# A change to a kernel

A Trainium2 kernel in Tile for eight cores. Each change is traced through the code before it is run; then its result is given, and at the end why.

## The inputs

From the reference program:

~~~python
kernel_name = 'mk_early_fusion_d1_tok_img768_r4_0e612b'
~~~

The reference program's inputs, by name, type and shape, before any split over the cores:

~~~text
x: bfloat16 [32, 3, 224, 224]
txt: bfloat16 [32, 77, 192]
L0_tok_W: bfloat16 [192, 3, 16, 16]
L0_tok_b: bfloat16 [192]
L0_attn_dw_w: bfloat16 [192, 1, 9]
L0_attn_pw_w: bfloat16 [12, 16, 16]
L0_attn_pw_b: bfloat16 [192]
L0_attn_ak_w: bfloat16 [12, 9, 16]
L0_attn_ak_b: bfloat16 [108]
L0_attn_pt_w: bfloat16 [192, 192]
L0_attn_pt_b: bfloat16 [192]
L0_ffn_Wg: bfloat16 [192, 8]
L0_ffn_W1: bfloat16 [8, 192, 1024]
L0_ffn_W2: bfloat16 [8, 512, 192]
~~~

## The kernel

This version passes the check below. Parts that the changes do not touch are left out, as marked.

~~~python
import numpy as np
import ml_dtypes
import concourse.bass as bass
import concourse.tile as tile
from concourse import mybir
from concourse.libnrt import PhysicalAddress
from concourse.replica_groups import get_dma_mask_from_physical
from concourse.libnrt import logical_to_physical_core_id
BF = mybir.dt.bfloat16
F32 = mybir.dt.float32
U32 = mybir.dt.uint32
I32 = mybir.dt.int32
ALU = mybir.AluOpType
ACTF = mybir.ActivationFunctionType
AX = mybir.AxisListType
NB = 4
L = 333
D = 192
T = 111
NT = 3
H = 12
KK = 9
IPG = 16
E = 8
HF = 512
CAP = int(1.2 * 32 * L / E)
REG = 768
CH = 256
RW = 196
BIG = 1 << 20
W = 400
def input_shard_spec():
    c = ("core_a", "core_b", "hbm")
    return {"x": (c, None, None, None), "txt": (c, None, None)}
def _hilbert(p):
    n = 1 << p
    pts = np.zeros((n * n, 2), dtype=np.int32)
# ... lines 38 to 53 left out
def _consts():
# ... lines 55 to 69 left out
    ut = np.zeros((128, 256), np.float32)
# ... lines 71 to 90 left out
    io = np.tile(np.arange(8, dtype=np.float32), (128, 1))
    z = np.zeros((128, 3 * 384), np.float32)
    z[0:98] = c["pm"]
    a = np.concatenate([si, mk, io], axis=1)
    b2 = np.concatenate([z, ut, val], axis=1)
    return (np.ascontiguousarray(a).astype(ml_dtypes.bfloat16),
            np.ascontiguousarray(b2).astype(ml_dtypes.bfloat16))
class Plan:
    HOP = 0.15
    EPS = 0.15
    def __init__(self, slots):
        self.free = {}
        self.slots = {k: [0.0] * n for k, n in slots.items()}
        self.done = {}
    def start(self, it):
        op = it["next"]
        if op[0] == "wait":
            if any(k not in self.done for k in op[1]):
                return None
            return max([it["t"]] + [self.done[k] for k in op[1]])
        if op[0] == "acq":
            h = sorted(self.slots[op[1]])
            return None if len(h) < op[2] else max(it["t"], h[op[2] - 1])
        return max(it["t"] + self.HOP, self.free.get(op[0], 0.0))
    def step(self, it):
        t = self.start(it)
        op = it["next"]
        if op[0] == "acq":
            self.slots[op[1]] = sorted(self.slots[op[1]])[op[2]:]
        elif op[0] != "wait":
            t += op[1]
            self.free[op[0]] = t
        it["t"] = t
        self.pull(it)
    def pull(self, it):
        while True:
            op = it["next"] = next(it["g"], None)
            if op is not None and op[0] == "rel":
                self.slots[op[1]] += [it["t"]] * op[2]
            elif op is not None and op[0] == "done":
                self.done[op[1]] = it["t"] + (op[2] if len(op) > 2 else 0.0)
            else:
                return
    def run(self, gens):
        live = []
        for pr, g in gens:
            it = {"g": g, "t": 0.0, "pr": pr}
            self.pull(it)
            live.append(it)
        while True:
            live = [it for it in live if it["next"] is not None]
            if not live:
                return
            c = [(self.start(it), it["pr"], i) for i, it in enumerate(live)]
            c = [x for x in c if x[0] is not None]
            t0 = min(x[0] for x in c)
            i = min((x for x in c if x[0] <= t0 + self.EPS), key=lambda x: (x[1], x[0]))[2]
            self.step(live[i])
def kernel(tc: tile.TileContext, ins: dict, outs: list) -> None:
# ... lines 150 to 152 left out
    V, A, G, P, S = nc.vector, nc.scalar, nc.gpsimd, nc.tensor, nc.sync
# ... lines 154 to 166 left out
    er = np.tile(np.arange(8, dtype=np.float32) * REG, (128, 1))
    dr_er = nc.inline_tensor(er, name="cst_er")
    xd = [nc.dram_tensor(f"xd{q}", [E * REG, RW], BF) for q in range(2)]
    yd = [nc.dram_tensor(f"yd{q}", [2 * L * 2, 192], BF) for q in range(2)]
    import contextlib
    with contextlib.ExitStack() as es:
        cp = es.enter_context(tc.sbuf_pool(name="consts", bufs=1))
        wk = es.enter_context(tc.sbuf_pool(name="work", bufs=3))
        sk = es.enter_context(tc.sbuf_pool(name="small", bufs=4))
        pk = es.enter_context(tc.sbuf_pool(name="prod", bufs=4))
        fk = es.enter_context(tc.sbuf_pool(name="ffn", bufs=3))
        f4 = es.enter_context(tc.sbuf_pool(name="ffn4", bufs=4))
        xk = es.enter_context(tc.sbuf_pool(name="slots", bufs=6))
        pmm = es.enter_context(tc.psum_pool(name="pmm", bufs=4))
        ptp = es.enter_context(tc.psum_pool(name="ptp", bufs=2))
        pff = es.enter_context(tc.psum_pool(name="pff", bufs=2))
        def ct(name, shape, dt=BF):
            return cp.tile(shape, dt, name=name)
        big = ct("big", [128, 8 * NB * NT * 192])
        RV = big[:].rearrange("p (r f) -> p r f", r=8)
        X = [big[:, b * 3136:(b + 1) * 3136].rearrange("p (h w) -> p h w", h=14) for b in range(NB)]
        Wn = big[:, 12544:14080].rearrange("p (c f) -> p c f", c=2)
        Wp = big[:, 14080:15616].rearrange("p (c j o) -> p c j o", c=2, j=8)
        WT = big[0:96, 16128:18176].rearrange("p (j o) -> p j o", j=8)
        xin = ins["x"]
        csa = ct("csa", [128, 152 + 36 + 8])
        A.dma_start(csa[:], dr_a[:])
        si, mk, io8 = csa[:, 0:152], csa[:, 152:188], csa[:, 188:196]
        ident = si[:, 8:136]
        wv = ins["L0_tok_W"].rearrange("o c y x -> o (c y x)")
        A.dma_start(Wn[:, 0, :], wv[0:128, :])
        A.dma_start(Wn[:, 1, :], wv[64:192, :])
        def load_x(b, sh, eng):
            for c in range(3):
                eng.dma_start(X[b][48 * sh + c * 16:48 * sh + c * 16 + 16, :, 0:224 - 8 * sh],
                              xin[b, c].rearrange("(ph py) w -> py ph w", py=16)[:, :, 8 * sh:224])
        def shift_x(b):
            flat = big[:, b * 3136:(b + 1) * 3136]
            S.dma_start(flat[48:96, 0:3128], flat[0:48, 8:3136])
# ... lines 206 to 214 left out
        ut = csb[:, 1152:1408]
# ... lines 216 to 222 left out
        with nc.allow_non_contiguous_dma(reason="small"):
# ... lines 224 to 243 left out
        with nc.allow_non_contiguous_dma(reason="small"):
# ... lines 245 to 259 left out
        WG = ct("WG", [128, 2, 8])
# ... lines 261 to 266 left out
        for c in range(2):
            for h in range(2):
                tp = ptp.tile([128, 1024], BF, name="tp")
# ... lines 270 to 272 left out
        HB = [ct(f"HB{b}", [128, NT, 192]) for b in range(NB)]
        XT0 = [ct(f"XT0_{b}", [128, W]) for b in range(NB)]
        XT1 = [ct(f"XT1_{q}", [128, W]) for q in range(NB // 2)]
        XN = [ct(f"XN{b}", [128, 640]) for b in range(NB)]
        H2 = HB
        XK = [ct(f"XK{b}", [128, NT, 2, RW]) for b in range(NB)]
        for t_ in (*XT0, *XT1):
            V.memset(t_[:, 0:4], 0.0)
            V.memset(t_[:, 388:W], 0.0)
        for t_ in XN:
# ... lines 283 to 286 left out
        OSB = ct("OSB", [128, NB, NT, 192])
        mh = ct("mh", [128, NT], F32)
        V.memset(mh[:], -0.5)
        TT = NB * NT
        OH = ct("OH", [128, TT, 16])
        WW = ct("WW", [128, TT, 2], F32)
        PS = ct("PS", [128, TT, 16], F32)
        DS = ct("DS", [128, TT, 2], U32)
        W1 = ct("W1", [128, E, 2, 1024])
        G.memset(W1[0:64, :, 1, :], 0.0)
        W2 = ct("W2", [128, E, 4, 192])
        for e in range(E):
            S.dma_start(W1[:, e, 0, :], ins["L0_ffn_W1"][e, 0:128, :])
            S.dma_start(W1[64:128, e, 1, :], ins["L0_ffn_W1"][e, 128:192, :])
            S.dma_start(W2[:, e, :, :], ins["L0_ffn_W2"][e].rearrange("(j p) d -> p j d", p=128))
        xz = ct("xz", [128, 3, RW])
        G.memset(xz[:], 0.0)
        G.memset(xz[:, :, 192:194].bitcast(I32), BIG)
        for q in range(2):
            S.dma_start(xd[q][:, :].rearrange("(p i r) w -> p i (r w)", i=16, r=3),
                        xz[:].rearrange("p r w -> p (r w)").unsqueeze(1).to_broadcast([128, 16, 3 * RW]))
        def layernorm(src, out_, nm):
            yield "DVE", 1.2
            st = sk.tile([128, NT, 6], F32, name="st" + nm)
            mv = sk.tile([128, NT, 2], F32, name="mv" + nm)
            for t in range(NT):
                V.bn_stats(st[:, t, :], src[:, t, :])
                V.bn_aggr(mv[:, t, :], st[:, t, :])
            rs = sk.tile([128, NT], F32, name="rs" + nm)
            rv = sk.tile([128, NT], F32, name="rv" + nm)
            V.tensor_scalar(rv[:], mv[:, :, 1], 1e-5, None, ALU.add)
            yield "POOL", 0.85
            G.tensor_tensor(rs[:], rv[:], mh[:], ALU.pow)
            yield "DVE", 0.1
            nb = sk.tile([128, NT], F32, name="nb" + nm)
            V.scalar_tensor_tensor(nb[:], mv[:, :, 0], -1.0, rs[:], ALU.mult, ALU.mult)
            yield "ACT", 1.3
            for t in range(NT):
                A.activation(out_(t), src[:, t, :], ACTF.Identity, bias=nb[:, t:t + 1], scale=rs[:, t:t + 1])
        def three():
            x0 = pmm.tile([128, 2, 256], F32, name="mm")
            x1 = pmm.tile([128, 2, 256], F32, name="mm")
            r = [x0[:, 0, 0:192], x0[:, 1, 0:192], x1[:, 0, 0:192]]
            return tuple(r) + (x0[:, :, 0:192],)
        def evac3(dst, src):
            A.copy(dst[:, 0:2], src[3])
            A.copy(dst[:, 2], src[2])
        def front(b):
            yT = wk.tile([128, 2, 196], BF, name="yT")
            yield "wait", [f"x{b}"]
            yield "acq", "ff", 1
            yield "PE", 2.4
            yps = pff.tile([128, 512], F32, name="ff")
            xv = X[b][0:96].rearrange("p h (w j) -> p j h w", j=16)
            for c in range(2):
                for j in range(8):
                    P.matmul(yps[:, c * 196:(c + 1) * 196], lhsT=WT[:, j, c * 128:(c + 1) * 128], rhs=xv[:, j, :, :],
                             start=(j == 0), stop=(j == 7))
            yield "ACT", 0.6
            for c in range(2):
                A.activation(yT[:, c, :], yps[:, c * 196:(c + 1) * 196], ACTF.Identity, bias=tokbf[:, c:c + 1])
            yield "rel", "ff", 1
            yield "acq", "tp", 1
            yield "PE", 0.45
            tp = ptp.tile([128, 1024], BF, name="tp")
            tpv = tp[0:98, 0:384].rearrange("p (a d) -> p a d", a=2)
            for a in range(2):
                P.transpose(tpv[:, a, 0:128], yT[:, 0, a * 98:(a + 1) * 98], ident)
                P.transpose(tpv[:, a, 64:192], yT[:, 1, a * 98:(a + 1) * 98], ident)
            yb = wk.tile([98, 2, 192], BF, name="yb")
            yield "DVE", 0.3
            V.tensor_copy(yb[:], tpv)
            yield "rel", "tp", 1
            yield "acq", "mm", 2
            yield "PE", 1.4
            hps = three()
            for t in range(NT):
                srcs = [(pm[0:98, a, t * 128:t * 128 + 128], yb[:, a, :]) for a in range(2)]
                srcs.append((pm[0:77, 2, t * 128:t * 128 + 128], txt[:, b, :]))
                for i, (l_, r_) in enumerate(srcs):
                    P.matmul(hps[t], lhsT=l_, rhs=r_, start=(i == 0), stop=(i == len(srcs) - 1))
            yield "ACT", 0.6
            evac3(HB[b], hps)
            yield "rel", "mm", 2
            yield from layernorm(HB[b], lambda t: XN[b][:, t * 192:t * 192 + 192], "1")
            lo = 64 if b % 2 else 128
            qq = 64 * (b % 2)
            for src, dst, r0, r1 in ((0, XT0[b], 0, 128), (lo, XT1[b // 2], qq, qq + 64)):
                yield "acq", "tp", 1
                yield "PE", 0.2
                tp = ptp.tile([128, 1024], BF, name="tp")
                for t in range(NT):
                    P.transpose(tp[:, t * 128:t * 128 + 128], XN[b][:, t * 192 + src:t * 192 + src + 128], ident)
                yield "ACT", 0.38
                A.copy(dst[r0:r1, 4:388].rearrange("c (p t) -> c t p", t=NT),
                       tp[r0:r1, 0:384].rearrange("c (t p) -> c t p", t=NT))
                yield "rel", "tp", 1
            yield "done", f"front{b}"
        CW = ct("CW", [128, 9, 2, 128])
        AK = ct("AK", [128, 3, 108])
        AKB = ct("AKB", [128, 108])
        PTW = ct("PTW", [128, 3, 192])
        PTB = ct("PTB", [128, 192])
# ... lines 390 to 397 left out
        def prep():
            yield "wait", ["small"]
            yield "acq", "tp", 2
            yield "DVE", 0.7
            V.tensor_tensor(bdT[:, 0, :].rearrange("p (h i) -> p h i", i=16),
                            mk[:, 0:12].unsqueeze(2).to_broadcast([128, 12, 16]),
                            pwn[:, 0, :].unsqueeze(1).to_broadcast([128, 12, 16]), ALU.mult)
            V.tensor_tensor(bdT[0:64, 1, :].rearrange("p (h i) -> p h i", i=16),
                            mk[0:64, 12:24].unsqueeze(2).to_broadcast([64, 12, 16]),
                            pwn[0:64, 1, :].unsqueeze(1).to_broadcast([64, 12, 16]), ALU.mult)
            tp = ptp.tile([128, 1024], BF, name="tp")
            P.transpose(tp[:, 0:128], bdT[:, 0, 0:128], ident)
            V.tensor_copy(bd[:, 0, :], tp[:, 0:128])
            for p in range(2):
                tp = ptp.tile([128, 1024], BF, name="tp")
                P.transpose(tp[64 * p:64 * p + 64, 0:64], bdT[0:64, 1, 128:192], ident[0:64, 0:64])
                V.tensor_copy(bd[64 * p:64 * p + 64, 1, 64 * p:64 * p + 64], tp[64 * p:64 * p + 64, 0:64])
            yield "rel", "tp", 2
            yield "DVE", 3.0
            for k in range(9):
                for c in range(2):
                    V.tensor_scalar(CW[:, k, c, :], bd[:, c, :], dwf[:, c, k:k + 1], None, ALU.mult)
            yield "acq", "tp", 2
            yield "DVE", 1.2
            V.tensor_tensor(akT[:].rearrange("p (h i) -> p h i", i=16),
                            mk[0:108, 24:36].unsqueeze(2).to_broadcast([108, 12, 16]),
                            akn[:].unsqueeze(1).to_broadcast([108, 12, 16]), ALU.mult)
            tp = ptp.tile([128, 1024], BF, name="tp")
            P.transpose(tp[:, 0:108], akT[:, 0:128], ident[0:108, 0:108])
            V.tensor_copy(AK[:, 0, :].rearrange("p (k h) -> p k h", h=12),
                          tp[:, 0:108].rearrange("p (h k) -> p k h", k=9))
            for p in range(2):
                tp = ptp.tile([128, 1024], BF, name="tp")
                P.transpose(tp[64 * p:64 * p + 64, 0:108], akT[:, 128:192], ident[0:108, 0:108])
                V.tensor_copy(AK[64 * p:64 * p + 64, 1 + p, :].rearrange("p (k h) -> p k h", h=12),
                              tp[64 * p:64 * p + 64, 0:108].rearrange("p (h k) -> p k h", k=9))
            V.tensor_copy(AKB[0:1, :].rearrange("p (k h) -> p k h", h=12),
                          akbr[:].rearrange("p (h k) -> p k h", k=9))
            yield "DVE", 2.0
            tp = ptp.tile([128, 1024], BF, name="tp")
            P.transpose(tp[:, 0:128], ptn[:, 0, 0:128], ident)
            P.transpose(tp[:, 128:192], ptn[0:64, 1, 0:128], ident[0:64, 0:64])
            V.tensor_copy(PTW[:, 0, :].rearrange("p (d h) -> p d h", h=12),
                          tp[:, 0:192].rearrange("p (h d) -> p d h", d=16))
            for p in range(2):
                tp = ptp.tile([128, 1024], BF, name="tp")
                P.transpose(tp[64 * p:64 * p + 64, 0:128], ptn[:, 0, 128:192], ident)
                P.transpose(tp[64 * p:64 * p + 64, 128:192], ptn[0:64, 1, 128:192], ident[0:64, 0:64])
                V.tensor_copy(PTW[64 * p:64 * p + 64, 1 + p, :].rearrange("p (d h) -> p d h", h=12),
                              tp[64 * p:64 * p + 64, 0:192].rearrange("p (h d) -> p d h", d=16))
            V.tensor_copy(PTB[0:1, :].rearrange("p (d h) -> p d h", h=12),
                          ptbr[:].rearrange("p (h d) -> p d h", d=16))
            yield "rel", "tp", 2
            yield "done", "prep"
        CA = {}
# ... lines 453 to 457 left out
        def conv(q):
            ca = ca_[q] = {}
            yield "wait", [f"front{2 * q}", f"front{2 * q + 1}", "prep"]
            for key, xt in (((0, XT0[2 * q])), ((1, XT0[2 * q + 1])), ((2, XT1[q]))):
                yield "acq", "ff", 1
                yield "PE", 1.6
                cps = pff.tile([128, 512], F32, name="ff")
                c = 1 if key == 2 else 0
                for k in range(9):
                    P.matmul(cps[:, 0:333], lhsT=CW[:, k, c, :], rhs=xt[:, k:k + 333], start=(k == 0), stop=(k == 8))
                ca[key] = CA[(q, key)]
                yield "DVE", 0.5
                V.scalar_tensor_tensor(ca[key][:, :, 0:T].rearrange("c t p -> c p t"),
                                       cps[:, 0:333].rearrange("c (p t) -> c p t", t=NT), pwbf[:, c:c + 1],
                                       xt[:, 4:337].rearrange("c (p t) -> c p t", t=NT), ALU.add, ALU.mult)
                yield "rel", "ff", 1
            yield "done", f"conv{q}"
        def attn(b):
            q, p = b // 2, b % 2
            yield "wait", [f"conv{q}"]
            ca = ca_[q]
            yield "acq", "img", 1
            yield "acq", "mm", 2
            yield "PE", 0.8
            vps = three()
            for t in range(NT):
                ls = slice(4 + t, 4 + t + 382, 3)
                P.matmul(vps[t], lhsT=XT0[b][:, ls], rhs=PTW[:, 0, :], start=True, stop=False)
                P.matmul(vps[t], lhsT=XT1[q][:, ls], rhs=PTW[:, 1 + p, :], start=False, stop=False)
                P.matmul(vps[t], lhsT=val[:, 0:128], rhs=PTB[:], start=False, stop=True)
            vs = wk.tile([128, NT, 192], BF, name="vs")
            yield "ACT", 0.6
            evac3(vs, vps)
            yield "rel", "mm", 2
            yield "acq", "mm", 1
            yield "PE", 0.45
            kps = pmm.tile([128, 512], F32, name="mm")
            for t in range(NT):
                kv = kps[:, t * 108:(t + 1) * 108]
                P.matmul(kv, lhsT=ca[p][:, t, :], rhs=AK[:, 0, :], start=True, stop=False)
                P.matmul(kv, lhsT=ca[2][:, t, :], rhs=AK[:, 1 + p, :], start=False, stop=False)
                P.matmul(kv, lhsT=val[:, 128:256], rhs=AKB[:], start=False, stop=True)
            kview = kps[:, 0:324].rearrange("p (t k h) -> p t k h", k=9, h=12)
            mx = sk.tile([128, NT, 12], F32, name="mx")
            yield "DVE", 0.85
            V.tensor_reduce(mx[:], kps[:, 0:324].rearrange("p (t k h) -> p t h k", k=9, h=12), AX.X, ALU.max)
            ks = wk.tile([128, NT, 9, 12], F32, name="ks")
            V.tensor_tensor(ks[:], kview, mx[:].unsqueeze(2).to_broadcast([128, NT, 9, 12]), ALU.subtract)
            ex = wk.tile([128, NT, 9, 12], BF, name="ex")
            yield "rel", "mm", 1
            yield "ACT", 0.36
            A.activation(ex[:], ks[:], ACTF.Exp)
            yield "DVE", 0.95
            sm = sk.tile([128, NT, 12], F32, name="sm")
            V.tensor_reduce(sm[:], ex[:].rearrange("p t k h -> p t h k"), AX.X, ALU.add)
            rc = sk.tile([128, NT, 12], BF, name="rc")
            with nc.allow_low_precision(reason="softmax weights are bf16"):
                V.reciprocal(rc[:], sm[:])
            wt = wk.tile([128, NT, 9, 12], BF, name="wt")
            V.tensor_tensor(wt[:], ex[:], rc[:].unsqueeze(2).to_broadcast([128, NT, 9, 12]), ALU.mult)
            yield "acq", "mm", 1
            yield "PE", 0.65
            sps = pmm.tile([128, 512], F32, name="mm")
            for k in range(9):
                for t in range(NT):
                    s, u = divmod(t + k - 4, 3)
                    P.matmul(sps[:, (k * 3 + u) * 12:(k * 3 + u) * 12 + 12], lhsT=si[:, 8 - s:136 - s], rhs=wt[:, t, k, :],
                             start=True, stop=True)
            ws = wk.tile([128, 9, NT, 12], BF, name="ws")
            yield "ACT", 0.35
            A.copy(ws[:], sps[:, 0:324].rearrange("p (k t h) -> p k t h", k=9, t=NT))
            yield "rel", "mm", 1
            yield "acq", "mm", 2
            yield "PE", 0.4
            aps = three()
            P.matmul(aps[3], lhsT=ident, rhs=HB[b][:, 0:2, :].rearrange("p t (h d) -> p t d h", d=16), start=True, stop=False)
            P.matmul(aps[2], lhsT=ident, rhs=HB[b][:, 2, :].rearrange("p (h d) -> p d h", d=16), start=True, stop=False)
            last = [max(x for x in range(9) if ((6 - x) % 3 == 2) == w) for w in (False, True)]
            for u in range(NT):
                yield "acq", "pr", 1
                yield "DVE", 0.97
                pr = pk.tile([128, 9, 16, 12], BF, name="pr")
# ... lines 540 to 550 left out
            yield "rel", "img", 1
            yield "rel", "mm", 2
            yield from layernorm(H2[b], lambda t: XK[b][:, t, 0, 0:192], "2")
            x2 = wk.tile([128, 2, NT, 128], BF, name="x2")
            for c in range(2):
                yield "acq", "tp", 1
                yield "PE", 0.2
                tp = ptp.tile([128, 1024], BF, name="tp")
                for t in range(NT):
                    P.transpose(tp[:, t * 128:t * 128 + 128], XK[b][:, t, 0, c * 64:c * 64 + 128], ident)
                yield "ACT", 0.38
                A.copy(x2[:, c, :, :], tp[:, 0:384].rearrange("p (t n) -> p t n", t=NT))
                yield "rel", "tp", 1
            yield "acq", "mm", 1
            yield "PE", 0.2
            lps = pmm.tile([128, 512], F32, name="mm")
            for t in range(NT):
                for c in range(2):
                    P.matmul(lps[:, t * 8:t * 8 + 8], lhsT=x2[:, c, t, :], rhs=WG[:, c, :], start=(c == 0), stop=(c == 1))
            yield "DVE", 1.2
            lg = sk.tile([128, NT, 8], F32, name="lg")
            V.tensor_copy(lg[:], lps[:, 0:24].rearrange("p (t e) -> p t e", t=NT))
            m8 = sk.tile([128, NT, 8], F32, name="m8")
            i8 = sk.tile([128, NT, 8], U32, name="i8")
            for t in range(NT):
                V.max(m8[:, t, :], lg[:, t, :])
                V.max_index(i8[:, t, :], m8[:, t, :], lg[:, t, :])
            ts = slice(b * NT, (b + 1) * NT)
            fi = sk.tile([128, NT, 2], F32, name="fi")
            V.tensor_copy(fi[:], i8[:, :, 0:2])
            oh = OH[:, ts, :].rearrange("p t (k e) -> p t k e", k=2)
            V.tensor_tensor(oh, fi[:].unsqueeze(3).to_broadcast([128, NT, 2, 8]),
                            io8.unsqueeze(1).unsqueeze(1).to_broadcast([128, NT, 2, 8]), ALU.is_equal)
            V.tensor_tensor(WW[:, ts, 0], m8[:, :, 1], m8[:, :, 0], ALU.subtract)
            yield "rel", "mm", 1
            yield "acq", "mm", 1
            yield "PE", 0.25
            pps = pmm.tile([128, 512], F32, name="mm")
            def rep(tt, n):
                return OH[0:T, tt, :].unsqueeze(1).to_broadcast([T, n, 16])
            mms = [(ut[0:T, 0:128], rep(b * NT + u, NT), 0) for u in range(NT)]
            mms += [(ident[0:T], rep(b * NT + u, NT - 1 - u), u + 1) for u in range(NT - 1)]
            if p:
                mms += [(ut[0:T, 128:256], rep((b - 1) * NT + u, NT), 0) for u in range(NT)]
            for i, (l_, r_, t0) in enumerate(mms):
                P.matmul(pps[:, t0 * 16:48], lhsT=l_, rhs=r_, start=(i == 0), stop=(i == len(mms) - 1))
            yield "DVE", 0.65
            V.tensor_copy(PS[:, ts, :], pps[:, 0:48].rearrange("p (t f) -> p t f", t=NT))
            sp = sk.tile([128, NT, 8], F32, name="sp")
            V.tensor_tensor(sp[:], PS[:, ts, 0:8], PS[:, ts, 8:16], ALU.add)
            V.tensor_tensor(sp[:], sp[:], ert[:].unsqueeze(1).to_broadcast([128, NT, 8]), ALU.add)
            sq = sk.tile([128, NT, 2, 8], F32, name="sq")
            V.tensor_tensor(sq[:], oh, sp[:].unsqueeze(2).to_broadcast([128, NT, 2, 8]), ALU.mult)
            sd = sk.tile([128, NT, 2], F32, name="sd")
# ... lines 605 to 610 left out
            for t in range(NT):
                for k in range(2):
                    yield "POOL", 0.95
                    i_ = G.indirect_dma_start(
                        xd[q][:, :], bass.IndirectOffsetOnAxis(ap=DS[0:T, b * NT + t, k:k + 1], axis=0),
                        XK[b][0:T, t, k, :], None)
                    tc.declare_no_dep(i_.ins, group=f"xd{q}", reason="slots are distinct")
                    tc.add_to_no_dep_group(f"xd{q}", i_.ins)
            yield "done", f"disp{b}", 2.0
        XS = {}
        def loads(q):
            yield "wait", [f"disp{2 * q}", f"disp{2 * q + 1}"]
            for e in range(E):
                yield "acq", "xs", 1
                yield "SP", 0.6
                xs = XS[(q, e)] = xk.tile([128, 2, RW], BF, name="xs")
                S.dma_start(xs[:], xd[q][e * REG:e * REG + CH, :].rearrange("(p c) w -> p c w", c=2))
                yield "done", f"load{q}{e}", 2.3
        def expert(q, e):
            yield "wait", [f"load{q}{e}"]
            xs = XS[(q, e)]
            def pt(pool, nm, dt=F32):
                return pool.tile([128, 2, 512 if dt == BF else 256], dt, name=nm)
            yield "acq", "exp", 1
            yield "acq", "tp", 1
            yield "PE", 0.3
            tx = pt(ptp, "tp", BF)
            for c in range(2):
                for h in range(2):
                    P.transpose(tx[:, h, c * 128:(c + 1) * 128], xs[:, c, h * 64:h * 64 + 128], ident)
            yield "ACT", 0.5
            xg = f4.tile([128, 2, 256], BF, name="xg")
            A.copy(xg[:], tx[:, :, 0:256])
            yield "rel", "tp", 1
            yield "acq", "act", 1
            act = fk.tile([128, 4, 256], BF, name="act")
            for j2 in range(2):
                yield "acq", "ff", 1
                yield "acq", "mm", 1
                yield "PE", 1.07
                gp = pt(pff, "ff")
                hp = pt(pmm, "mm")
                for dst, off in ((gp, 512), (hp, 0)):
                    for i in range(2):
                        j = 2 * j2 + i
                        for c in range(2):
                            P.matmul(dst[:, i, :], lhsT=W1[:, e, c, off + j * 128:off + (j + 1) * 128],
                                     rhs=xg[:, c, :], start=(c == 0), stop=(c == 1))
                yield "ACT", 0.5
                sl = fk.tile([128, 2, 256], BF, name="sl")
                A.activation(sl[:], gp[:], ACTF.Silu)
                yield "rel", "ff", 1
                yield "DVE", 0.6
                V.tensor_tensor(act[:, 2 * j2:2 * j2 + 2, :], hp[:], sl[:], ALU.mult)
                yield "rel", "mm", 1
            yield "acq", "mm", 1
            yield "PE", 0.85
            yp = pt(pmm, "mm")
            for c in range(2):
                for j in range(4):
                    P.matmul(yp[:, c, 0:192], lhsT=act[:, j, c * 128:(c + 1) * 128], rhs=W2[:, e, j, :],
                             start=(j == 0), stop=(j == 3))
            yield "DVE", 0.47
            ys = f4.tile([128, 2, 192], BF, name="ys")
            V.tensor_copy(ys[:], yp[:, :, 0:192])
            yield "rel", "act", 1
            yield "rel", "mm", 1
            for c in range(2):
                yield "POOL", 0.95
                i_ = G.indirect_dma_start(
                    yd[q][:, :], bass.IndirectOffsetOnAxis(ap=xs[:, c, 192:194].bitcast(U32), axis=0),
                    ys[:, c, :], None, oob_is_err=False)
                tc.declare_no_dep(i_.ins, group=f"yd{q}", reason="rows are distinct")
                tc.add_to_no_dep_group(f"yd{q}", i_.ins)
            yield "rel", "exp", 1
            yield "rel", "xs", 1
            yield "done", f"exp{q}{e}", 2.0
        WE = ct("WE", [128, TT, 2], F32)
        def capacity():
            yield "wait", [f"route{b}" for b in range(NB)]
            yield "acq", "mm", 1
            yield "PE", 0.4
            cps_ = pmm.tile([128, 512], F32, name="mm")
            for t in range(TT):
                n = T
                h0 = 16 * (t // 6)
                P.matmul(cps_[:, h0:h0 + 16], lhsT=ut[0:n, 128:256], rhs=OH[0:n, t, :], start=(t % 6 == 0), stop=(t % 6 == 5))
            yield "DVE", 0.2
            ch = ct("ch", [128, 2, 16], F32)
            V.tensor_copy(ch[:], cps_[:, 0:32].rearrange("p (a f) -> p a f", a=2))
            cnt = ct("cnt", [1, 16], F32)
            V.tensor_tensor(cnt[:], ch[0:1, 0, :], ch[0:1, 1, :], ALU.add)
            every = ct("every", [1, 8, 16], F32)
            yield "wait", ["disp3"]
            yield "rel", "mm", 1
            yield "POOL", 6.0
            cc = ccs[0] = es.enter_context(tc.collective(replica_groups=[list(range(8))], shared_outs=[every[:], RV], sems=4))
            inc = cc.remote_dma_broadcast_einops(every[:], cnt[:], remote_sem=cc.sems[3], repeat="R p f -> S p R f")
            cc.wait_inc(cc.sems[3], inc, acquire=[every[:]])
            yield "DVE", 0.3
            em = ct("em", [1, 8, 16], F32)
            V.tensor_tensor(em[:], every[:], rmask[:].rearrange("p (r f) -> p r f", r=8), ALU.mult)
            bs = ct("bs", [1, 16], F32)
            V.tensor_reduce(bs[:], em[:].rearrange("p r f -> p f r"), AX.X, ALU.add)
            onef = ct("onef", [1, 128], F32)
            G.memset(onef[:], 1.0)
            yield "acq", "mm", 1
            yield "PE", 0.1
            bps = pmm.tile([128, 512], F32, name="mm")
            P.matmul(bps[:, 0:16], lhsT=onef[:], rhs=bs[:], start=True, stop=True)
            yield "DVE", 1.3
            base = ct("base", [128, 2, 16], F32)
            V.tensor_copy(base[:, 0, :], bps[:, 0:16])
            V.tensor_tensor(base[:, 1, :], base[:, 0, :], ch[:, 0, :], ALU.add)
            pos = ct("pos", [128, TT, 16], F32)
            V.tensor_tensor(pos[:].rearrange("p (a t) f -> p a t f", a=2), PS[:].rearrange("p (a t) f -> p a t f", a=2),
                            base[:].unsqueeze(2).to_broadcast([128, 2, 6, 16]), ALU.add)
            V.tensor_tensor(pos[:], pos[:], OH[:], ALU.mult)
            kp = ct("kp", [128, TT, 2], F32)
            V.tensor_reduce(kp[:], pos[:].rearrange("p t (k e) -> p t k e", k=2), AX.X, ALU.add)
            V.tensor_scalar(kp[:], kp[:], float(CAP), None, ALU.is_lt)
            yield "rel", "mm", 1
            yield "ACT", 1.6
            ed = ct("ed", [128, TT], F32)
            A.activation(ed[:], WW[:, :, 0], ACTF.Exp)
            yield "DVE", 0.5
            dn = ct("dn", [128, TT], F32)
            V.tensor_scalar(dn[:], ed[:], 1.0, None, ALU.add)
            V.reciprocal(dn[:], dn[:])
            V.tensor_tensor(WE[:, :, 1], ed[:], dn[:], ALU.mult)
            V.tensor_copy(WE[:, :, 0], dn[:])
            V.tensor_tensor(WE[:], WE[:], kp[:], ALU.mult)
            yield "done", "cap"
        ccs = {}
        def combine(b):
            q, p = b // 2, b % 2
            yield "wait", ["cap"] + [f"exp{q}{e}" for e in range(E)]
            yield "SP", 3.0
            yy = pk.tile([128, 9, 16, 12], BF, name="pr")[:].rearrange("p a b c -> p (a b c)")[:, 0:1152].rearrange("p (t k d) -> p t k d", t=NT, k=2)
            S.dma_start(yy[0:T].rearrange("p t k d -> p (t k d)"),
                        yd[q][p * 2 * L:(p + 1) * 2 * L, :].rearrange("(p r) d -> p (r d)", p=T))
            for t in range(NT):
                n = T
                tt = b * NT + t
                yield "DVE", 0.7
                ac = wk.tile([128, 192], F32, name="ac")
                V.scalar_tensor_tensor(ac[0:n], yy[0:n, t, 0, :], WE[0:n, tt, 0:1], H2[b][0:n, t, :], ALU.mult, ALU.add)
                V.scalar_tensor_tensor(OSB[0:n, b, t, :], yy[0:n, t, 1, :], WE[0:n, tt, 1:2], ac[0:n], ALU.mult, ALU.add)
        ov = out.rearrange("(r b) (p t) d -> b p r (t d)", b=NB, t=NT)
        def arms(engines):
            for arm in tc.SwitchCoreId(engines, n=256):
                me = arm.logical % 8
                l0 = arm.logical - me
                yield arm, me, [logical_to_physical_core_id(l0 + r, arm.node_id_4) for r in range(8)]
        def send(arm, me, phys, sem, b0, b1):
            pa = PhysicalAddress.from_phys(phys[0], node_id=arm.node_id_4)
            ccs[0].remote_dma(RV[0:T, me, b0 * 576:b1 * 576], OSB[0:T, b0:b1].rearrange("p b t d -> p (b t d)"),
                          remote_sem=ccs[0].sems[sem], pid=pa.pnc, routing_id=pa.rid,
                          dma_engine_mask=get_dma_mask_from_physical(phys[me], phys[0]))
        def store(phys, sem, b0, b1):
            tot = 0
            for r in range(1, 8):
                tot += bin(get_dma_mask_from_physical(phys[r], phys[0])).count("1")
            for b in range(b0, b1):
                S.dma_start(ov[b, :, 0], OSB[0:T, b].rearrange("p t d -> p (t d)"))
            ccs[0].wait_inc(ccs[0].sems[sem], tot, acquire=[RV[:, :, b0 * 576:b1 * 576]])
            for b in range(b0, b1):
                S.dma_start(ov[b, :, 1:8], RV[0:T, 1:8, b * 576:(b + 1) * 576])
        Pool, SP = mybir.EngineType.Pool, mybir.EngineType.SP
        def stream(*gens):
            for g in gens:
                yield from g
        ET = mybir.EngineType
        plan = Plan({"mm": 4, "tp": 2, "ff": 2, "img": 3, "exp": 4, "act": 3, "xs": 6, "pr": 4})
        man = {ET.PE, ET.Activation, ET.DVE, ET.Pool}
        LATE = 5
        plan.done.update(x0=17.5, x1=21.5, x2=22.5, x3=24.0, small=17.0)
        plan.free.update(PE=17.0, ACT=17.0, DVE=17.0, POOL=17.0)
        with tc.manual_schedule(engines=man):
            plan.run([(0, front(0)), (1, front(1)), (2, prep()), (3, front(2)), (4, front(3)),
                      (5, conv(0)), (6, attn(0)), (7, attn(1)), (8, conv(1)), (9, attn(2)), (10, attn(3)),
                      (11, loads(0)),
                      (11, stream(*[expert(0, e) for e in range(0, E, 4)])),
                      (12, stream(*[expert(0, e) for e in range(1, E, 4)])),
                      (13, stream(*[expert(0, e) for e in range(2, E, 4)])),
                      (13, stream(*[expert(0, e) for e in range(3, E, 4)])),
                      (14, capacity()), (14, loads(1)),
                      (15, stream(*[expert(1, e) for e in range(0, LATE, 4)])),
                      (16, stream(*[expert(1, e) for e in range(1, LATE, 4)])),
                      (17, stream(*[expert(1, e) for e in range(2, LATE, 4)])),
                      (17, stream(*[expert(1, e) for e in range(3, LATE, 4)])),
                      (18, stream(combine(0), combine(1)))])
        for arm, me, phys in arms([Pool, SP]):
            if me:
                send(arm, me, phys, 0, 0, 2)
            else:
                ccs[0].wait_entry_barrier(synchronizes=[RV])
                store(phys, 0, 0, 2)
        with tc.manual_schedule(engines=man):
            plan.run([(e, expert(1, e)) for e in range(LATE, E)] + [(20, combine(2)), (21, combine(3))])
        for arm, me, phys in arms([Pool, SP]):
            if me:
                send(arm, me, phys, 1, 2, 3)
                send(arm, me, phys, 2, 3, 4)
            else:
                store(phys, 1, 2, 3)
                store(phys, 2, 3, 4)
~~~

## The check

Each version is built for the chip and then run in the instruction-level simulator with its race detector on. The run must end, and the outputs must be finite and agree with the reference within bounds. A version can fail by a data race, a semaphore race, a deadlock, NaN or inf, wrong values, a read of memory that it has not written, or a refusal by the build. The simulator fills memory that was never written with NaN and refuses most reads of bytes that still belong to an earlier tile. Tile gives a tile its slot at its first write; tiles of one tag take their slots in the order in which the code first writes them, while other ready work may be reordered; a deadlock over slots is found when the kernel is built. The race detector takes semaphore waits and drains, with what follows from them, as order. Queue order serves between TensorE's matmuls and transposes, except in the row-tile case below; on another engine it does not order a compute instruction's write after an earlier compute instruction's read, whatever the distance. It also counts as data races, when nothing orders them, two engines on one PSUM bank and 32-partition quadrant, reads included; two matmuls from different row tiles of one tiling mode into one bank and quadrant; and two Pool instructions in which different Q7 cores both read or both write the same 16 partitions, the cores being counted from each operand's start partition. A wait on an engine's compute instruction covers its earlier compute instructions. Most reads of SBUF or PSUM bytes last written under another tensor's name are refused, padding included.

## Change 1, to the kernel above

~~~diff
--- before.py
+++ after.py
@@ -177,7 +177,7 @@
         fk = es.enter_context(tc.sbuf_pool(name="ffn", bufs=3))
         f4 = es.enter_context(tc.sbuf_pool(name="ffn4", bufs=4))
         xk = es.enter_context(tc.sbuf_pool(name="slots", bufs=6))
-        pmm = es.enter_context(tc.psum_pool(name="pmm", bufs=4))
+        pmm = es.enter_context(tc.psum_pool(name="pmm", bufs=1))
         ptp = es.enter_context(tc.psum_pool(name="ptp", bufs=2))
         pff = es.enter_context(tc.psum_pool(name="pff", bufs=2))
         def ct(name, shape, dt=BF):
@@ -305,6 +305,18 @@
         for q in range(2):
             S.dma_start(xd[q][:, :].rearrange("(p i r) w -> p i (r w)", i=16, r=3),
                         xz[:].rearrange("p r w -> p (r w)").unsqueeze(1).to_broadcast([128, 16, 3 * RW]))
+        MM = [pmm.tile([128, 512], F32, name=f"mm{i}") for i in range(4)]
+        turn = [0, 0]
+        for m in MM:
+            V.memset(m[:], 0.0)
+        def bank():
+            turn[0] += 1
+            return MM[turn[0] % 4][:]
+        def bank2():
+            return bank().rearrange("p (a f) -> p a f", a=2)
+        SL = [ct(f"SL{i}", [128, 2, 256]) for i in range(3)]
+        for t_ in SL:
+            G.memset(t_[:], 0.0)
         def layernorm(src, out_, nm):
             yield "DVE", 1.2
             st = sk.tile([128, NT, 6], F32, name="st" + nm)
@@ -324,8 +336,7 @@
             for t in range(NT):
                 A.activation(out_(t), src[:, t, :], ACTF.Identity, bias=nb[:, t:t + 1], scale=rs[:, t:t + 1])
         def three():
-            x0 = pmm.tile([128, 2, 256], F32, name="mm")
-            x1 = pmm.tile([128, 2, 256], F32, name="mm")
+            x0, x1 = bank2(), bank2()
             r = [x0[:, 0, 0:192], x0[:, 1, 0:192], x1[:, 0, 0:192]]
             return tuple(r) + (x0[:, :, 0:192],)
         def evac3(dst, src):
@@ -491,7 +502,7 @@
             yield "rel", "mm", 2
             yield "acq", "mm", 1
             yield "PE", 0.45
-            kps = pmm.tile([128, 512], F32, name="mm")
+            kps = bank()
             for t in range(NT):
                 kv = kps[:, t * 108:(t + 1) * 108]
                 P.matmul(kv, lhsT=ca[p][:, t, :], rhs=AK[:, 0, :], start=True, stop=False)
@@ -517,7 +528,7 @@
             V.tensor_tensor(wt[:], ex[:], rc[:].unsqueeze(2).to_broadcast([128, NT, 9, 12]), ALU.mult)
             yield "acq", "mm", 1
             yield "PE", 0.65
-            sps = pmm.tile([128, 512], F32, name="mm")
+            sps = bank()
             for k in range(9):
                 for t in range(NT):
                     s, u = divmod(t + k - 4, 3)
@@ -563,7 +574,7 @@
                 yield "rel", "tp", 1
             yield "acq", "mm", 1
             yield "PE", 0.2
-            lps = pmm.tile([128, 512], F32, name="mm")
+            lps = bank()
             for t in range(NT):
                 for c in range(2):
                     P.matmul(lps[:, t * 8:t * 8 + 8], lhsT=x2[:, c, t, :], rhs=WG[:, c, :], start=(c == 0), stop=(c == 1))
@@ -585,7 +596,7 @@
             yield "rel", "mm", 1
             yield "acq", "mm", 1
             yield "PE", 0.25
-            pps = pmm.tile([128, 512], F32, name="mm")
+            pps = bank()
             def rep(tt, n):
                 return OH[0:T, tt, :].unsqueeze(1).to_broadcast([T, n, 16])
             mms = [(ut[0:T, 0:128], rep(b * NT + u, NT), 0) for u in range(NT)]
@@ -626,15 +637,49 @@
                 xs = XS[(q, e)] = xk.tile([128, 2, RW], BF, name="xs")
                 S.dma_start(xs[:], xd[q][e * REG:e * REG + CH, :].rearrange("(p c) w -> p c w", c=2))
                 yield "done", f"load{q}{e}", 2.3
-        def expert(q, e):
-            yield "wait", [f"load{q}{e}"]
-            xs = XS[(q, e)]
-            def pt(pool, nm, dt=F32):
-                return pool.tile([128, 2, 512 if dt == BF else 256], dt, name=nm)
+        CN = [ct(f"CN{q}", [128, 8], F32) for q in range(2)]
+        CM = ct("CM", [1, 2, 8], I32)
+        CO = ct("CO", [1, 2, 8], I32)
+        CX = ct("CX", [1, 2], I32)
+        CXX = ct("CXX", [1, 1], I32)
+        REGS = {}
+        def counts(q):
+            yield "wait", [f"route{2 * q}", f"route{2 * q + 1}"]
+            yield "acq", "mm", 1
+            yield "PE", 0.4
+            cps = bank()
+            for k in range(2):
+                for t in range(6):
+                    P.matmul(cps[:, 0:8], lhsT=ut[0:T, 128:256], rhs=OH[0:T, 6 * q + t, 8 * k:8 * k + 8],
+                             start=(k == 0 and t == 0), stop=(k == 1 and t == 5))
+            yield "DVE", 0.7
+            V.tensor_copy(CN[q][:], cps[:, 0:8])
+            hf = sk.tile([1, 8], F32, name="hf")
+            V.tensor_scalar(hf[:], CN[q][0:1, :], 0.5, 0.25, ALU.mult, ALU.add)
+            V.tensor_scalar(hf[:], hf[:], 1.0, 128.0, ALU.max, ALU.min)
+            V.tensor_copy(CM[:, q, :], hf[:])
+            V.tensor_copy(CO[:, q, :], CN[q][0:1, :])
+            with nc.allow_low_precision(reason="integers"):
+                V.tensor_reduce(CX[:, q:q + 1], CN[q][0:1, :], AX.X, ALU.max)
+            yield "rel", "mm", 1
+            for eng, ty in ((P, mybir.EngineType.PE), (A, mybir.EngineType.Activation)):
+                yield "PE" if eng is P else "ACT", 0.8
+                for e in range(E):
+                    REGS[(q, e, ty)] = nc.values_load(CM[0:1, q, e:e + 1], engines=[ty], min_val=1, max_val=128,
+                                                      skip_runtime_bounds_check_because="clamped above")
+            yield "done", f"cnt{q}", 0.3
+        SHP, SHA = P.shape_register(0), A.shape_register(0)
+        def expert(q, e, main=True, xs=None):
+            if main:
+                yield "wait", [f"load{q}{e}", f"cnt{q}"]
+                xs = XS[(q, e)]
+                mp, ma = REGS[(q, e, mybir.EngineType.PE)], REGS[(q, e, mybir.EngineType.Activation)]
+            else:
+                mp = ma = 128
             yield "acq", "exp", 1
             yield "acq", "tp", 1
             yield "PE", 0.3
-            tx = pt(ptp, "tp", BF)
+            tx = ptp.tile([128, 2, 512], BF, name="tp")
             for c in range(2):
                 for h in range(2):
                     P.transpose(tx[:, h, c * 128:(c + 1) * 128], xs[:, c, h * 64:h * 64 + 128], ident)
@@ -647,25 +692,31 @@
             for j2 in range(2):
                 yield "acq", "ff", 1
                 yield "acq", "mm", 1
-                yield "PE", 1.07
-                gp = pt(pff, "ff")
-                hp = pt(pmm, "mm")
+                yield "PE", 0.85
+                gp = pff.tile([128, 2, 256], F32, name="ff")
+                hp = bank2()
+                P.move_shape([SHP], [[(1, mp), (128, 2)]])
                 for dst, off in ((gp, 512), (hp, 0)):
                     for i in range(2):
                         j = 2 * j2 + i
                         for c in range(2):
-                            P.matmul(dst[:, i, :], lhsT=W1[:, e, c, off + j * 128:off + (j + 1) * 128],
-                                     rhs=xg[:, c, :], start=(c == 0), stop=(c == 1))
-                yield "ACT", 0.5
-                sl = fk.tile([128, 2, 256], BF, name="sl")
-                A.activation(sl[:], gp[:], ACTF.Silu)
+                            P.matmul(dst[:, i, :].rearrange("p (c n) -> p c n", c=2).shape_from_register(SHP),
+                                     W1[:, e, c, off + j * 128:off + (j + 1) * 128],
+                                     xg[:, c, :].rearrange("p (c n) -> p c n", c=2).shape_from_register(SHP),
+                                     start=(c == 0), stop=(c == 1))
+                yield "ACT", 0.4
+                turn[1] += 1
+                sl = SL[turn[1] % 3]
+                A.move_shape([SHA], [[(1, ma), (128, 4)]])
+                A.activation(sl[:].rearrange("p i (c n) -> p (i c) n", c=2).shape_from_register(SHA),
+                             gp[:].rearrange("p i (c n) -> p (i c) n", c=2).shape_from_register(SHA), ACTF.Silu)
                 yield "rel", "ff", 1
                 yield "DVE", 0.6
-                V.tensor_tensor(act[:, 2 * j2:2 * j2 + 2, :], hp[:], sl[:], ALU.mult)
+                V.tensor_tensor(act[:, 2 * j2:2 * j2 + 2, :], hp, sl[:], ALU.mult)
                 yield "rel", "mm", 1
             yield "acq", "mm", 1
             yield "PE", 0.85
-            yp = pt(pmm, "mm")
+            yp = bank2()
             for c in range(2):
                 for j in range(4):
                     P.matmul(yp[:, c, 0:192], lhsT=act[:, j, c * 128:(c + 1) * 128], rhs=W2[:, e, j, :],
@@ -680,17 +731,32 @@
                 i_ = G.indirect_dma_start(
                     yd[q][:, :], bass.IndirectOffsetOnAxis(ap=xs[:, c, 192:194].bitcast(U32), axis=0),
                     ys[:, c, :], None, oob_is_err=False)
-                tc.declare_no_dep(i_.ins, group=f"yd{q}", reason="rows are distinct")
-                tc.add_to_no_dep_group(f"yd{q}", i_.ins)
+                if main:
+                    tc.declare_no_dep(i_.ins, group=f"yd{q}", reason="rows are distinct")
+                    tc.add_to_no_dep_group(f"yd{q}", i_.ins)
             yield "rel", "exp", 1
             yield "rel", "xs", 1
             yield "done", f"exp{q}{e}", 2.0
+        def overflow():
+            v = nc.values_load(CXX[:], min_val=0, max_val=2 * L, skip_runtime_bounds_check_because="a count of tokens")
+            with tc.If(v > CH):
+                for q in range(2):
+                    for e in range(E):
+                        n = nc.values_load(CO[0:1, q, e:e + 1], min_val=0, max_val=2 * L,
+                                           skip_runtime_bounds_check_because="a count of tokens")
+                        for m in range(1, 3):
+                            with tc.If(n > m * CH):
+                                xs = xk.tile([128, 2, RW], BF, name="xs")
+                                S.dma_start(xs[:], xd[q][e * REG + m * CH:e * REG + (m + 1) * CH, :]
+                                            .rearrange("(p c) w -> p c w", c=2))
+                                for _ in expert(q, e, False, xs):
+                                    pass
         WE = ct("WE", [128, TT, 2], F32)
         def capacity():
-            yield "wait", [f"route{b}" for b in range(NB)]
+            yield "wait", ["cnt0", "cnt1"]
             yield "acq", "mm", 1
             yield "PE", 0.4
-            cps_ = pmm.tile([128, 512], F32, name="mm")
+            cps_ = bank()
             for t in range(TT):
                 n = T
                 h0 = 16 * (t // 6)
@@ -700,6 +766,7 @@
             V.tensor_copy(ch[:], cps_[:, 0:32].rearrange("p (a f) -> p a f", a=2))
             cnt = ct("cnt", [1, 16], F32)
             V.tensor_tensor(cnt[:], ch[0:1, 0, :], ch[0:1, 1, :], ALU.add)
+            V.tensor_tensor(CXX[:], CX[:, 0:1], CX[:, 1:2], ALU.max)
             every = ct("every", [1, 8, 16], F32)
             yield "wait", ["disp3"]
             yield "rel", "mm", 1
@@ -716,7 +783,7 @@
             G.memset(onef[:], 1.0)
             yield "acq", "mm", 1
             yield "PE", 0.1
-            bps = pmm.tile([128, 512], F32, name="mm")
+            bps = bank()
             P.matmul(bps[:, 0:16], lhsT=onef[:], rhs=bs[:], start=True, stop=True)
             yield "DVE", 1.3
             base = ct("base", [128, 2, 16], F32)
@@ -783,23 +850,25 @@
         ET = mybir.EngineType
         plan = Plan({"mm": 4, "tp": 2, "ff": 2, "img": 3, "exp": 4, "act": 3, "xs": 6, "pr": 4})
         man = {ET.PE, ET.Activation, ET.DVE, ET.Pool}
-        LATE = 5
+        LATE, MID = 4, 6
         plan.done.update(x0=17.5, x1=21.5, x2=22.5, x3=24.0, small=17.0)
         plan.free.update(PE=17.0, ACT=17.0, DVE=17.0, POOL=17.0)
         with tc.manual_schedule(engines=man):
             plan.run([(0, front(0)), (1, front(1)), (2, prep()), (3, front(2)), (4, front(3)),
                       (5, conv(0)), (6, attn(0)), (7, attn(1)), (8, conv(1)), (9, attn(2)), (10, attn(3)),
-                      (11, loads(0)),
+                      (11, counts(0)), (11, loads(0)),
                       (11, stream(*[expert(0, e) for e in range(0, E, 4)])),
                       (12, stream(*[expert(0, e) for e in range(1, E, 4)])),
                       (13, stream(*[expert(0, e) for e in range(2, E, 4)])),
                       (13, stream(*[expert(0, e) for e in range(3, E, 4)])),
-                      (14, capacity()), (14, loads(1)),
+                      (14, counts(1)), (14, capacity()), (14, loads(1)),
                       (15, stream(*[expert(1, e) for e in range(0, LATE, 4)])),
                       (16, stream(*[expert(1, e) for e in range(1, LATE, 4)])),
                       (17, stream(*[expert(1, e) for e in range(2, LATE, 4)])),
-                      (17, stream(*[expert(1, e) for e in range(3, LATE, 4)])),
-                      (18, stream(combine(0), combine(1)))])
+                      (17, stream(*[expert(1, e) for e in range(3, LATE, 4)]))])
+        overflow()
+        with tc.manual_schedule(engines=man):
+            plan.run([(15, stream(*[expert(1, e) for e in range(LATE, MID)])), (16, stream(combine(0), combine(1)))])
         for arm, me, phys in arms([Pool, SP]):
             if me:
                 send(arm, me, phys, 0, 0, 2)
@@ -807,7 +876,7 @@
                 ccs[0].wait_entry_barrier(synchronizes=[RV])
                 store(phys, 0, 0, 2)
         with tc.manual_schedule(engines=man):
-            plan.run([(e, expert(1, e)) for e in range(LATE, E)] + [(20, combine(2)), (21, combine(3))])
+            plan.run([(e, expert(1, e)) for e in range(MID, E)] + [(20, combine(2)), (21, combine(3))])
         for arm, me, phys in arms([Pool, SP]):
             if me:
                 send(arm, me, phys, 1, 2, 3)
~~~

### Trace

1. The diff, hunk by hunk.
   - `pmm` goes from `bufs=4` to `bufs=1`. Four tiles `mm0` to `mm3` are made and zeroed, `bank()` hands them out in rotation through `turn[0] % 4`, and three zeroed `SL` tiles arrive.
   - `three`, `kps`, `sps`, `lps`, `pps`, `hp`, `yp`, `cps_` and `bps` take banks from `bank()` or `bank2()`.
   - `counts(q)` adds the count tiles CN, CM, CO, CX and register loads on PE and Activation.
   - `expert` runs its first matmuls and its Silu with a register count. `sl` becomes `SL[turn[1] % 3]`.
   - `overflow()` handles rows 256 to 767 of an expert under `tc.If`.
   - `capacity` waits for `cnt0` and `cnt1` and writes CXX. The plan gets `counts`, `LATE, MID = 4, 6` and a second plan after the overflow.

2. PSUM space. Four one-bank tags with `bufs=1` give 4 banks. `ptp` holds `[128,1024]` BF, 2 KiB, twice, and `pff` holds two more. The total is 8 banks, all that exist. The old `sl` tag used 3 x 1024 B and SL uses 3 x 1024 B, so SBUF growth is a few hundred bytes.

3. Are partial outputs legal to read later? `gp` is written through `[(1, mp), (128, 2)]` per `i`, and Silu reads `[(1, ma), (128, 4)]`. Both counts come from the same `CM[0:1, q, e:e+1]`, so Silu reads only written columns. `hp` is read whole, but `V.memset(m[:], 0.0)` wrote every byte under the same name. The rest of SL comes from `G.memset(t_[:], 0.0)`. Stale columns hold finite numbers.

4. Do stale columns reach an output? `xs` takes row `2p + c`, so n tokens fill columns p below ceil(n/2) in each half. `hf` is n/2 + 0.25: n = 7 gives 3.75 and n = 8 gives 4.25. Rounding to nearest gives 4 and 4, as needed. Truncation would give 3 for n = 7; the Trainium skill does not say which conversion applies. The clamp keeps 1 to 128. Slots beyond n carry `BIG`, and the scatter has `oob_is_err=False`, so their rows are dropped.

5. The count matmuls: 12 matmuls into `cps[:, 0:8]`, with start on the first alone and stop on the last. Summing both halves of OH over six tiles gives tokens per expert for the pair. `REGS` is filled before `done cnt{q}`, and main experts wait for that key. This closes, apart from the rounding.

6. Can a second `start` disturb a finished group? In `hp`, `i = 1, c = 0` starts after the `i = 0` group is complete. The PSUM page says `first_mm` clears bits, not data, so half 0 survives.

7. Overflow slots. With `LATE = 4`, pair-1 experts 4 to 7 still hold four `xs` tiles, since `loads(1)` ran in the first plan. Six slots leave two for the tile inside the If. The overflow scatter skips the no-dep declaration, which leaves ordering on. No deadlock shows here.

8. Now the rotation. The plan's `mm` resource is a count: `self.slots[op[1]] = sorted(self.slots[op[1]])[op[2]:]` removes credits, and `rel` appends them back. It has no bank identity. A holder releasing early returns a credit that another generator may spend while an older holder still computes. Before, the pool tied a slot to a tile: a new tile got a slot only once one was released. Now `return MM[turn[0] % 4][:]` picks the next bank whether or not its former user is finished. Does any holder outlive a lap of four?

9. Short holders: `kps` is read by two DVE operations and released; `sps` has one ACT copy. The long holder is `aps = three()` in `attn`. It takes two banks, starts groups with `start=True, stop=False`, then runs three trips of `yield "DVE", 0.97` with the products, and reaches `rel mm 2` after them. The lines inside the trips are left out, but the groups opened before the loop are closed and evacuated before that release. The hold spans at least about 3 us of DVE time plus any DVE contention.

10. Numbers. Suppose `aps` of one image takes turns k+1 and k+2. Two credits remain. Others then spend k+3 and k+4, and once either returns, k+5 is handed out: `(k+5) % 4 == (k+1) % 4`, the first `aps` bank. So three other allocations during one `aps` hold suffice.

11. Does the plan permit that? The fronts use 2 each, 8 in all, so the rotation starts the attention phase at a multiple of 4. Images 0 and 1 can move nearly in step: `vps` 2+2, `kps` 1+1, `sps` 1+1, `aps` 2+2. With both `aps` held, no credit is free, so no lap happens there. When image 0 releases, image 2 can take turns 5 and 6 beyond them, which are image 0's old banks. Its `kps` is the next turn, image 1's first `aps` bank, if image 1 is still accumulating; its third DVE trip competes with image 0's higher-priority layernorm. That one is close.

12. Later phases are denser. While image 2 (priority 8 to 9) or image 3 (10) holds `aps`, images 0 and 1 at priority 6 and 7 may take `lps` and `pps`, their 1.2 and 0.65 us of DVE work comes first, `counts(0)` takes a bank, and experts take `hp` twice and `yp` once each. Two free credits turning over in 1 to 2 us give three allocations within a hold of 4 us or more. Expert `hp` holders at priority 11 to 17 can likewise be starved of DVE while higher-priority users circle the ring.

13. Would Tile guard it? Tile orders accesses to one tile as the code writes them. The intruding matmul is traced after the early `aps` matmuls and before the later ones. With `start=True` it overwrites and clears bits over the bank, and the next `aps` matmul overwrites or adds onto foreign data. All of it is ordered by dependencies, so no race is reported; no slot is contended, so no deadlock arises. On a chip, H2 of that image gets finite but wrong numbers.

14. Other places. `SL` rotates over 3; `act` has 3 credits, and each `act` holder uses one SL tile at a time, but a starved holder could be lapped in the same way, again with finite wrong data. The register-shaped operands and the many `values_load` calls depend on builder behaviour that cannot be settled here, leaving some chance of a refusal.

15. Weighing. The strongest fault is the ring without identity in step 8, fed by the long `aps` hold; it depends on the plan's order, which left-out lines influence, so it is likely rather than certain. A build refusal comes next, and truncation in `hf` would also give wrong values. The forecast is wrong values.

Verdict before the run: it gives wrong values (chance of passing: 30 in 100).

### Result

The version deadlocked.

~~~text
concourse.bass_interp.DeadlockException: Deadlock detected!
Tile xs_2570 (needed by I-2561, BassTileConditionalBlock from kernel.py::742) is waiting for a slot of tag 'xs' (without tag= or offset=, a tile's tag is its name) of pool 'slots' (bufs=6); only 4 of that tag's slots are held (by xs_2330, xs_2348, xs_2434, xs_2502), but this control-flow block can't start until as many are free as its body uses.
If the tiles on a line above must be live at the same time, raise bufs= for their tag or give some of them another tag.
Core 0, ins I-4373, InstDMACopy from kernel.py::817 deadlocked waiting for instruction I-2960, InstDMACopy from kernel.py::731 to complete in instruction I-4373
Core 0, ins I-4373, InstDMACopy from kernel.py::817 deadlocked waiting for instruction I-3070, InstDMACopy from kernel.py::731 to complete in instruction I-4373
Core 0, ins I-4373, InstDMACopy from kernel.py::817 deadlocked waiting for instruction I-3236, InstDM
~~~

## Trying a fix

The message names `xs_2570`, needed by I-2561, the conditional block of line 742, the outer `with tc.If(v > CH):` in `overflow`. Four of six `xs` slots are held: with `LATE = 4`, `loads(1)` has loaded eight pair-1 tiles, but experts 4 to 7 are traced after that block. Its nested bodies name 32 more `xs` tiles, and two free slots are too few; step 7 counted one tile at a time. I-4373, `combine`'s load at 817, waits behind the block's scatters at 731; the message is cut there. The change's `xs = xk.tile` in `overflow` set this off. A repair must give the overflow storage that no pending expert holds; one slot suffices. The rotations of `MM` and `SL` also hand out slots without knowing who is finished, so credits need identities.

~~~diff
--- before.py
+++ after.py
@@ -103,4 +103,14 @@
         self.slots = {k: [0.0] * n for k, n in slots.items()}
         self.done = {}
+        self.ring = {"mm": list(range(4)), "act": list(range(3))}
+        self.held = {"mm": [], "act": []}
+    def take(self, k):
+        i = self.ring[k].pop(0)
+        self.held[k].append(i)
+        return i
+    def give(self, k, n):
+        if k in self.ring:
+            for _ in range(n):
+                self.ring[k].append(self.held[k].pop(0))
     def start(self, it):
         op = it["next"]
@@ -125,7 +135,9 @@
     def pull(self, it):
         while True:
+            self.held = it.setdefault("held", {"mm": [], "act": []})
             op = it["next"] = next(it["g"], None)
             if op is not None and op[0] == "rel":
                 self.slots[op[1]] += [it["t"]] * op[2]
+                self.give(op[1], op[2])
             elif op is not None and op[0] == "done":
                 self.done[op[1]] = it["t"] + (op[2] if len(op) > 2 else 0.0)
@@ -307,10 +319,8 @@
                         xz[:].rearrange("p r w -> p (r w)").unsqueeze(1).to_broadcast([128, 16, 3 * RW]))
         MM = [pmm.tile([128, 512], F32, name=f"mm{i}") for i in range(4)]
-        turn = [0, 0]
         for m in MM:
             V.memset(m[:], 0.0)
         def bank():
-            turn[0] += 1
-            return MM[turn[0] % 4][:]
+            return MM[plan.take("mm")][:]
         def bank2():
             return bank().rearrange("p (a f) -> p a f", a=2)
@@ -656,5 +666,5 @@
             V.tensor_copy(CN[q][:], cps[:, 0:8])
             hf = sk.tile([1, 8], F32, name="hf")
-            V.tensor_scalar(hf[:], CN[q][0:1, :], 0.5, 0.25, ALU.mult, ALU.add)
+            V.tensor_scalar(hf[:], CN[q][0:1, :], 0.5, 0.5, ALU.mult, ALU.add)
             V.tensor_scalar(hf[:], hf[:], 1.0, 128.0, ALU.max, ALU.min)
             V.tensor_copy(CM[:, q, :], hf[:])
@@ -690,4 +700,5 @@
             yield "acq", "act", 1
             act = fk.tile([128, 4, 256], BF, name="act")
+            sl = SL[plan.take("act")]
             for j2 in range(2):
                 yield "acq", "ff", 1
@@ -706,6 +717,4 @@
                                      start=(c == 0), stop=(c == 1))
                 yield "ACT", 0.4
-                turn[1] += 1
-                sl = SL[turn[1] % 3]
                 A.move_shape([SHA], [[(1, ma), (128, 4)]])
                 A.activation(sl[:].rearrange("p i (c n) -> p (i c) n", c=2).shape_from_register(SHA),
@@ -747,9 +756,10 @@
                         for m in range(1, 3):
                             with tc.If(n > m * CH):
-                                xs = xk.tile([128, 2, RW], BF, name="xs")
+                                xs = ct("XO", [128, 2, RW])
                                 S.dma_start(xs[:], xd[q][e * REG + m * CH:e * REG + (m + 1) * CH, :]
                                             .rearrange("(p c) w -> p c w", c=2))
-                                for _ in expert(q, e, False, xs):
-                                    pass
+                                for op in expert(q, e, False, xs):
+                                    if op[0] == "rel":
+                                        plan.give(op[1], op[2])
         WE = ct("WE", [128, TT, 2], F32)
         def capacity():
~~~

The overflow tile gets a tag of its own with one slot, which no waiting expert holds, so the block can start. It costs 800 bytes per partition. Banks and `SL` tiles now return at `rel`, so no live holder is lapped; a left-out release that does not match would fail in Python. Adding 0.5 gives enough columns under truncation or rounding. Hidden risks are the register-shaped operands, the many conditional blocks and SBUF space. A pass is somewhat likelier than not. Chance of passing: 62 in 100.

The patched version passed the check.

The pass confirms that one overflow slot outside tag `xs` lets the block start; the patched version was not run on a chip. The patch cures the fault. `XO` has one slot, so the load of an overflow chunk waits for the last use of the chunk before it, and one `SL` tile per expert makes its second Silu wait for its first product. The bank and `SL` bookkeeping and the 0.5 in `hf` had no run of their own, so neither hazard is proven.

## Why change 1 failed

The rule comes from the message: a control-flow block cannot start until as many slots of a tag are free as its body uses. The slots held here are released by experts 4 to 7, which are traced after the block and share its tags `tp`, `ff`, `xg` and `act`, so block and experts wait for each other. Before the change the early loads stood before no block that takes an `xs` slot, and each tile only waited for the next release.

On a chip. The build stops while the instructions are being ordered, so no program exists and nothing reaches a chip.

The trace in hindsight. Step 7 went wrong: "Six slots leave two for the tile inside the If ... No deadlock shows here." The four held tiles were counted correctly. It was then assumed that one tile inside the If needs one slot and can be served like straight-line code, although the block starts as one unit and its body reuses the tag.

The ring of steps 8 to 13 was ranked first although it was only possible. No run shows it: the first build stopped, and the patched version ties banks and `SL` tiles to their holders together with the cure, so its pass does not tell whether the rings of steps 8 and 14 did harm. The same holds for the rounding of step 4. Step 15 left a deadlock out of its ranking altogether.

To carry over. When a Tile If is put between early loads and their consumers, count the slots of each tag that stay held across it and compare the rest with the slots that the whole body uses of that tag. Slots are not tiles named: the body names `XO` 32 times and passed with one slot. The block starts as one unit and cannot wait for releases that must themselves come after it, as those of experts 4 to 7 must through the tags they share with it.
